# A change to a kernel

A Trainium2 kernel in raw Bass. Each change is traced through the code before it is run; then its result is given, and at the end why.

## The inputs

From the reference program:

~~~python
kernel_name = 'mk_dlrm_tower_d1_rec_r8_636a32'
~~~

The reference program's inputs, by name, type and shape:

~~~text
dense_ctx: float32 [512, 16]
ids: int32 [512, 27]
tbl_0: float32 [1250, 128]
tbl_1: float32 [12500, 128]
tbl_2: float32 [125000, 128]
tbl_3: float32 [1000, 128]
tbl_4: float32 [1000, 128]
tbl_5: float32 [1250, 128]
tbl_6: float32 [1250, 128]
tbl_7: float32 [1000, 128]
tbl_8: float32 [1000, 128]
tbl_9: float32 [1250, 128]
tbl_10: float32 [1250, 128]
tbl_11: float32 [12500, 128]
tbl_12: float32 [1000, 128]
tbl_13: float32 [1000, 128]
tbl_14: float32 [12500, 128]
tbl_15: float32 [12500, 128]
tbl_16: float32 [1000, 128]
tbl_17: float32 [1250, 128]
tbl_18: float32 [1250, 128]
tbl_19: float32 [1000, 128]
tbl_20: float32 [1000, 128]
tbl_21: float32 [1250, 128]
tbl_22: float32 [12500, 128]
tbl_23: float32 [1250, 128]
tbl_24: float32 [12500, 128]
tbl_25: float32 [1250, 128]
tbl_26: float32 [1000, 128]
W_top1: float32 [367, 512]
b_top1: float32 [512]
W_top2: float32 [512, 256]
b_top2: float32 [256]
W_top3: float32 [256, 1]
~~~

## The kernel

This version passes the check below.

~~~python
from contextlib import ExitStack
import concourse.bass as bass
from concourse import mybir
F32 = mybir.dt.float32
F32R = mybir.dt.float32r
I32 = mybir.dt.int32
U32 = mybir.dt.uint32
ALU = mybir.AluOpType
ACT = mybir.ActivationFunctionType
P = 128
QUAD = 32
QUADS = P // QUAD
BANK = 512
TGROUP = 4
EXACT_ROWS = 4096
ROWBUFS = 32
WARMUP = 5
WARM_AGAIN = 4
TABLEBUFS = 3
HOTBUFS = 16
HIGHS_FIRST = 4
HOTS_FIRST = 2
TILES = 4
PAIR = 2
HALVED = 2
LATE_TILES = 2
MOVED_SETS = ((1, 4), (5, 7), (8, 10))
SETS = ((3, 4), (7, 8), (12, 13), (16, 19), (20, 26))
PICKED = tuple(t for tables in SETS for t in tables)
def low_columns(features):
    return features - 1 - QUADS * TILES
def pair_place(lower, upper, features):
    low = low_columns(features)
    if upper > low:
        return (upper - low - 1) % QUADS, lower, (upper - low - 1) // QUADS
    j = [first <= upper <= last for first, last in MOVED_SETS].index(True)
    return j, moved_row(j, features) + lower, upper - MOVED_SETS[j][0]
def moved_row(j, features):
    return features - 1 if j == 0 else features - 1 - QUADS
def slot_order(features):
    return list(PICKED) + [t for t in range(features) if t not in PICKED]
def dlrm_tower(nc, ids, ids_picked, dense, picked, gathered, w1, b1, w2, b2, w3, out):
    K = len(picked)
    F = K + len(gathered)
    CHUNKS = ids.shape[1]
    DROWS, B = dense.shape[1:]
    D = gathered[0].shape[1]
    H1 = w1.shape[2]
    H2 = w2.shape[2]
    OB1, OB2 = H1 // P, H2 // P
    PR = 125
    NSETS = len(SETS)
    WHOLE = NSETS - HALVED
    WIDTH = [len(tables) for tables in SETS]
    FIRST = [sum(WIDTH[:p]) for p in range(NSETS)]
    PER_ROW = [picked[FIRST[p]].shape[0] // PR for p in range(NSETS)]
    HOT = [sum(PER_ROW[:p]) for p in range(NSETS + 1)]
    MOST = max(PER_ROW)
    SET_OF = [p for p in range(NSETS) for _ in range(WIDTH[p])]
    BLOCKS = P // QUADS
    REGION = 16
    REGIONS = BLOCKS // REGION
    assert D == P and B == CHUNKS * P == BANK and F <= QUAD - DROWS and OB1 == 4 and OB2 == 2
    assert min(PER_ROW) == MOST and max(WIDTH) <= PAIR and HOT[NSETS] - HOT[WHOLE] <= HOTBUFS and HALVED == 2
    assert all(picked[i].shape[0] == PR * PER_ROW[SET_OF[i]] <= EXACT_ROWS for i in range(K))
    LOW = low_columns(F)
    MOVED = moved_row(1, F)
    MOVES = len(MOVED_SETS)
    assert LOW == MOVED_SETS[-1][1] and CHUNKS == 4
    assert all(moved_row(j, F) + last <= QUAD for j, (first, last) in enumerate(MOVED_SETS))
    assert all(last - first + 1 <= (TILES if j == 0 else TILES - 1) for j, (first, last) in enumerate(MOVED_SETS))
    assert w1.shape[1] == TILES
    LATE = F - QUADS * LATE_TILES
    LATE_COLUMNS = F - LATE
    GROUP_STARTS = [K + n for n in (0, 3, 6, 9, 13, 17)]
    GROUPS = list(zip(GROUP_STARTS[:-1], GROUP_STARTS[1:]))
    NG = len(GROUPS)
    END = CHUNKS * NG - 1
    LASTC = CHUNKS - 1
    STAGED = LASTC - 1
    EARLY_GROUPS = LASTC * NG + sum(b <= LATE for a, b in GROUPS)
    HALF = TGROUP // 2
    WHILE_PICKING = (1, 3, 5, 6, 7)
    assert NG == 5 and LOW <= K and max(b - a for a, b in GROUPS) <= TGROUP and NSETS == 5
    assert GROUP_STARTS[NG] == F and LATE in GROUP_STARTS and GROUP_STARTS[NG - 1] == F - TGROUP
    assert BLOCKS * 2 * LATE_COLUMNS <= BANK
    with ExitStack() as ctx:
        def sb(name, shape, dt=F32, within=ctx):
            return within.enter_context(nc.sbuf_tensor(name, shape, dt))
        def ps(name, shape):
            return ctx.enter_context(nc.psum_tensor(name, shape, F32))
        def sem(name):
            return ctx.enter_context(nc.semaphore(name))
        idx = sb("idx", [P, CHUNKS, F - K], I32)
        rows = sb("rows", [P, ROWBUFS, D])
        with ExitStack() as loading:
            ids_int = sb("ids_int", [K, B], I32, within=loading)
        embT = sb("embT", [P, B, QUAD])
        pairs = sb("pairs", [P, CHUNKS, TILES, P])
        ident = sb("ident", [P, P])
        w3_sb = sb("w3_sb", [P, OB2])
        b1_sb = sb("b1_sb", [P, OB1])
        b2_sb = sb("b2_sb", [P, OB2])
        with ExitStack() as picking:
            table = sb("table", [PR, TABLEBUFS, MOST, D], within=picking)
            ids_f = sb("ids_f", [K, B], F32R, within=picking)
            chooser = sb("chooser", [K, K], F32R, within=picking)
            rownum = sb("rownum", [PR, MOST], within=picking)
            wanted = sb("wanted", [PR, 2, PAIR, B], within=picking)
            high = sb("high", [PR, 2, PAIR, MOST, D], F32R, within=picking)
            low = sb("low", [PR, 2, PAIR, MOST, D], F32R, within=picking)
            onehot = sb("onehot", [PR, HOTBUFS, PAIR, B], F32R, within=picking)
        w1_sb = sb("w1_sb", [P, TILES, H1])
        w2_sb = sb("w2_sb", [P, OB1, H2])
        stage = sb("stage", [LOW, 2, LOW, P])
        h1 = sb("h1", [P, 2, OB1, P])
        h2 = sb("h2", [P, 2, OB2, P])
        y_sb = sb("y_sb", [1, B])
        acc = ps("acc", [P, 4, BANK])
        wide = ps("wide", [P, 2, BANK])
        tp = ps("tp", [P, 2, TGROUP, P])
        s_ids = sem("s_ids")
        s_idsp = sem("s_idsp")
        s_w1 = sem("s_w1")
        s_w2 = sem("s_w2")
        s_small = sem("s_small")
        s_dense = sem("s_dense")
        s_y = sem("s_y")
        s_rownum = sem("s_rownum")
        s_table = [sem(f"s_table{i}") for i in range(TABLEBUFS)]
        s_gath = [[sem(f"s_gath{c}_{q}") for q in range(NG)] for c in range(CHUNKS)]
        s_zeroident = sem("s_zeroident")
        s_ident = sem("s_ident")
        s_cleared = sem("s_cleared")
        s_padded = sem("s_padded")
        s_idsf = sem("s_idsf")
        s_chooser = sem("s_chooser")
        s_spread = sem("s_spread")
        s_wanted = sem("s_wanted")
        s_onehot = sem("s_onehot")
        s_high = sem("s_high")
        s_low = sem("s_low")
        s_used = sem("s_used")
        s_half = sem("s_half")
        s_pickout = sem("s_pickout")
        s_halfout = sem("s_halfout")
        s_tp = sem("s_tp")
        s_emb = [sem(f"s_emb{i}") for i in range(2)]
        s_embend = [sem(f"s_embend_{e}") for e in ("dve", "act")]
        s_gram = sem("s_gram")
        s_pairs = [sem(f"s_pairs_{e}") for e in ("dve", "act")]
        s_stage = [sem(f"s_stage_{e}") for e in ("dve", "act")]
        s_lategram = sem("s_lategram")
        s_late = [sem(f"s_late_{e}") for e in ("dve", "act")]
        s_moved = [sem(f"s_moved{i}") for i in range(2)]
        s_h1 = sem("s_h1")
        s_h1out = [sem(f"s_h1out{i}") for i in range(2)]
        s_h2 = sem("s_h2")
        s_h2out = [sem(f"s_h2out{i}") for i in range(2)]
        s_yacc = sem("s_yacc")
        s_yout = sem("s_yout")
        def h1_order(c):
            return (0, 1, 2, 3) if c % 2 == 0 else (2, 3, 0, 1)
        def h1_bank(c, o):
            return tp[:, o, 0, :] if c == LASTC and o < 2 else acc[:, o, 0:P]
        def h2_bank(c, o):
            return h1_bank(c, h1_order(c)[o])
        def y_bank(c):
            return h2_bank(c, 0)[0:1]
        def h1_done(c, o):
            return c * OB1 + h1_order(c).index(o) + 1
        def h1_left(c, o):
            return 2 * c + h1_order(c).index(o) // 2 + 1
        def moved_count(c):
            return 16 * MOVES * (c // 2 + 1)
        def pick_bank(p, t):
            return PAIR * (p % 2) + t
        def half_done(p, half):
            return HALVED * half + p - WHOLE + 1
        def products(h, columns):
            return wide[:, h, 0:REGION * columns].rearrange("p (g n) -> p g n", g=REGION)
        def sample(c, s, g):
            return c * P + s * BLOCKS + g
        def of_sample(c, s, g, a, b):
            return embT[:, sample(c, s, g):sample(c, s, g) + 1, a:b].rearrange("d o t -> d (o t)")
        def row(c, t):
            return rows[:, (c * (F - K) + t - K) % ROWBUFS, :]
        def groups_before(n):
            c, t = n // (F - K), n % (F - K) + K
            return c * NG + sum(a <= t for a, b in GROUPS)
        def emb_out(copy, n):
            c, (a, b) = n // NG, GROUPS[n % NG]
            return copy(embT[:, c * P:(c + 1) * P, a:b], tp[:, n % 2, 0:b - a, :].rearrange("d t b -> d b t"))
        def end_out(copy, bank):
            a = F - TGROUP + HALF * bank
            return copy(embT[:, LASTC * P:(LASTC + 1) * P, a:a + HALF],
                        tp[:, bank, 0:HALF, :].rearrange("d t b -> d b t"))
        def columns_out(copy, c, h, s, rows_of, tiles, quadrants=range(QUADS)):
            b0 = s * BLOCKS + h * REGION
            for j in quadrants:
                last = copy(pairs[QUAD * j:QUAD * j + rows_of.shape[0], c, tiles, b0:b0 + REGION],
                            rows_of[:, :, j:j + QUADS * (tiles.stop - tiles.start - 1) + 1:QUADS]
                            .rearrange("p g r -> p r g"))
            return last
        def parted_out(copy, c, h, strips):
            for s in strips:
                found = products(h, F - 1)[QUAD * s:QUAD * s + F - 1]
                columns_out(copy, c, h, s, found[:, :, LOW:F - 1], slice(0, TILES), (0, QUADS - 1))
                columns_out(copy, c, h, s, found[0:MOVED, :, LOW:F - 1], slice(0, TILES - 1), range(1, QUADS - 1))
                last = columns_out(copy, c, h, s, found[:, :, LOW + QUADS * (TILES - 1):F - 1],
                                   slice(TILES - 1, TILES), range(1, QUADS - 1))
            return last
        def stage_out(copy, c, h, s, columns):
            b0 = s * BLOCKS + h * REGION
            return copy(stage[:, c % 2, :, b0:b0 + REGION],
                        products(h, columns)[QUAD * s:QUAD * s + LOW, :, 0:LOW].rearrange("p g r -> p r g"))
        def pairs_out(copy, c, h, strips):
            for s in strips:
                columns_out(copy, c, h, s, products(h, F - 1)[QUAD * s:QUAD * s + F - 1, :, LOW:F - 1], slice(0, TILES))
                last = stage_out(copy, c, h, s, F - 1)
            return last
        def early_out(copy, h, strips):
            for s in strips:
                last = columns_out(copy, LASTC, h, s, products(h, LATE - 1)[QUAD * s:QUAD * s + LATE - 1, :, LOW:LATE - 1],
                                   slice(0, TILES - LATE_TILES))
            return last
        def two_samples(u, g, a, b):
            b0 = LASTC * P + 2 * (u * BLOCKS + g)
            return embT[:, b0:b0 + 2, a:b]
        def late_out(copy, tiles, quadrants, strips):
            r0, r1 = tiles
            count = F - 1 if r1 == TILES else MOVED
            found = wide[:, 0, 0:BLOCKS * 2 * LATE_COLUMNS].rearrange("p (g u n) -> p g u n", u=2, n=LATE_COLUMNS)
            for s in strips:
                b0 = s // 2 * 2 * BLOCKS + s % 2
                for j in quadrants:
                    n = QUADS * (r0 - TILES + LATE_TILES) + j
                    last = copy(pairs[QUAD * j:QUAD * j + count, LASTC, r0:r1, b0:b0 + 2 * BLOCKS - 1:2],
                                found[QUAD * s:QUAD * s + count, :, s % 2, n:n + QUADS * (r1 - r0 - 1) + 1:QUADS]
                                .rearrange("p g r -> p r g"))
            return last
        block = ctx.enter_context(nc.Block())
        @block.sync
        def _(sp):
            def load_table(i):
                if i >= TABLEBUFS:
                    sp.wait_ge(s_low, i - TABLEBUFS + 1)
                k = PER_ROW[SET_OF[i]]
                rows_of = picked[i].rearrange("(p k) d -> p k d", k=k)
                cut = PR // 16 * 16
                for a, b in ((0, cut), (cut, PR)):
                    sp.dma_start(table[a:b, i % TABLEBUFS, 0:k, :], rows_of[a:b]).then_inc(s_table[i % TABLEBUFS], 16)
            sp.dma_start(idx[:, :, :], ids).then_inc(s_ids, 16)
            sp.dma_start(ids_int[:, :], ids_picked).then_inc(s_idsp, 16)
            for i in range(K):
                load_table(i)
            sp.dma_start(w3_sb[:, :], w3).then_inc(s_small, 16)
            sp.dma_start(b1_sb[:, :], b1).then_inc(s_small, 16)
            sp.dma_start(b2_sb[:, :], b2).then_inc(s_small, 16)
            sp.wait_ge(s_cleared, 1)
            for r in range(TILES):
                sp.dma_start(pairs[P - DROWS:P, :, r, :],
                             dense[r].rearrange("d (c b) -> d c b", c=CHUNKS)).then_inc(s_dense, 16)
            sp.wait_ge(s_low, K)
            sp.dma_start(w1_sb[:, :, :], w1).then_inc(s_w1, 16)
            sp.dma_start(w2_sb[:, :, :], w2).then_inc(s_w2, 16)
            def move(c):
                for j, (first, last) in enumerate(MOVED_SETS):
                    at = QUAD * j + moved_row(j, F)
                    sp.dma_start(pairs[at:at + last, c, 0:last - first + 1, :],
                                 stage[0:last, c % 2, first - 1:last, :]).then_inc(s_moved[c % 2], 16)
            def store_y(c):
                sp.wait_ge(s_yout, c + 1)
                sp.dma_start(out[c], y_sb[0:1, c * P:(c + 1) * P]).then_inc(s_y, 16)
            for c in range(CHUNKS):
                for e in range(2):
                    if c < STAGED:
                        sp.wait_ge(s_pairs[e], REGIONS * (c + 1))
                    else:
                        sp.wait_ge(s_stage[e], c - STAGED + 1)
                        if c < LASTC:
                            sp.wait_ge(s_pairs[e], REGIONS * c + 1)
                move(c)
            for c in range(CHUNKS):
                store_y(c)
            sp.wait_ge(s_y, 16 * CHUNKS)
        @block.gpsimd
        def _(pool):
            nc.gpsimd.iota(rownum[:, :], base=0, pattern=[[1, MOST]], channel_multiplier=MOST,
                           allow_small_or_imprecise_dtypes=True).then_inc(s_rownum, 1)
            nc.gpsimd.memset(ident[:, :], 0.0).then_inc(s_zeroident, 1)
            pool.wait_ge(s_zeroident, 1)
            nc.gpsimd.affine_select(out=ident[:, :], in_=ident[:, :], compare_op=ALU.not_equal, fill=1.0,
                                    base=0, pattern=[[-1, P]], channel_multiplier=1).then_inc(s_ident, 1)
            pool.wait_ge(s_ids, 16)
            for c in range(CHUNKS):
                for q, (a, b) in enumerate(GROUPS):
                    for t in range(a, b):
                        n = c * (F - K) + t - K
                        if n >= ROWBUFS:
                            pool.wait_ge(s_tp, groups_before(n - ROWBUFS))
                        pool.indirect_dma_start(
                            row(c, t), None, gathered[t - K],
                            bass.IndirectOffsetOnAxis(ap=idx[:, c, t - K:t - K + 1].bitcast(U32), axis=0),
                        ).then_inc(s_gath[c][q], 16)
        @block.tensor
        def _(pe):
            def spread(p):
                if p >= 1:
                    pe.wait_ge(s_wanted, p)
                for t in range(WIDTH[p]):
                    last = nc.tensor.matmul(wide[:, t, :], chooser[:, FIRST[p] + t:FIRST[p] + t + 1].to_broadcast([K, P]), ids_f[:, :],
                                            start=True, stop=True)
                last.then_inc(s_spread, 1)
            def pick(p):
                def times(part, t, k, start, stop):
                    return nc.tensor.matmul(acc[:, pick_bank(p, t), :], part[:, p % 2, t, k, :],
                                            onehot[:, (HOT[p] + k) % HOTBUFS, t, :], start=start, stop=stop)
                if p >= 2:
                    pe.wait_ge(s_pickout, p - 1)
                first = HIGHS_FIRST if p == 0 else 1
                for t in range(WIDTH[p]):
                    pe.wait_ge(s_high, FIRST[p] + t + 1)
                    for k in range(first):
                        if t == 0:
                            pe.wait_ge(s_onehot, HOT[p] + k + 1)
                        times(high, t, k, k == 0, False)
                if p == 0:
                    spread(1)
                for t in range(WIDTH[p]):
                    pe.wait_ge(s_low, FIRST[p] + t + 1)
                    for k in range(first):
                        last = times(low, t, k, False, False)
                        if t == WIDTH[p] - 1:
                            last.then_inc(s_used, 1)
                for k in range(first, PER_ROW[p]):
                    pe.wait_ge(s_onehot, HOT[p] + k + 1)
                    for t in range(WIDTH[p]):
                        times(high, t, k, False, False)
                        last = times(low, t, k, False, k == PER_ROW[p] - 1)
                    last.then_inc(s_used, 1)
            def pick_half(p, half, k0, k1):
                cols = slice(half * (B // 2), (half + 1) * (B // 2))
                if k0 == 0 and half == 0:
                    pe.wait_ge(s_pickout, p - 1)
                    for t in range(WIDTH[p]):
                        pe.wait_ge(s_high, FIRST[p] + t + 1)
                        pe.wait_ge(s_low, FIRST[p] + t + 1)
                if k0 == 0 and half == 1:
                    pe.wait_ge(s_halfout, half_done(p, 0))
                for k in range(k0, k1):
                    if half == 0:
                        pe.wait_ge(s_onehot, HOT[p] + k + 1)
                    for t in range(WIDTH[p]):
                        for part in (high, low):
                            last = nc.tensor.matmul(acc[:, pick_bank(p, t), cols], part[:, p % 2, t, k, :],
                                                    onehot[:, (HOT[p] + k) % HOTBUFS, t, cols],
                                                    start=(k == 0 and part is high),
                                                    stop=(k == PER_ROW[p] - 1 and part is low))
                if k1 == PER_ROW[p]:
                    last.then_inc(s_half, 1)
            def transposes(n):
                c, (a, b) = n // NG, GROUPS[n % NG]
                pe.wait_ge(s_gath[c][n % NG], 16 * (b - a))
                if n >= 2:
                    pe.wait_ge(s_emb[n % 2], n // 2)
                for t in range(a, b):
                    last = nc.tensor.transpose(tp[:, n % 2, t - a, :], row(c, t), ident[:, :])
                last.then_inc(s_tp, 1)
            def last_transposes():
                pe.wait_ge(s_gath[LASTC][NG - 1], 16 * TGROUP)
                for n in range(TGROUP):
                    bank = n // HALF
                    if n == HALF * bank:
                        pe.wait_ge(s_emb[bank], (END + 1 - bank) // 2)
                    last = nc.tensor.transpose(tp[:, bank, n % HALF, :], row(LASTC, F - TGROUP + n),
                                               ident[:, :])
                    if n == HALF * bank + HALF - 1:
                        last.then_inc(s_tp, 1)
            def gram(c, h, part):
                n = c * REGIONS + h
                columns = F - 1 if c < LASTC else LATE - 1
                groups = NG * (c + 1) if c < LASTC else EARLY_GROUPS
                if part == 0:
                    pe.wait_ge(s_halfout, HALVED * (c // 2 + 1))
                    for bank in range(2):
                        pe.wait_ge(s_emb[bank], (groups + 1 - bank) // 2)
                    if n >= 2:
                        for e in range(2):
                            pe.wait_ge(s_pairs[e], n - 1)
                for g in range(part * (REGION // 2), (part + 1) * (REGION // 2)):
                    for s in range(QUADS):
                        last = nc.tensor.matmul(products(h, columns)[QUAD * s:QUAD * s + columns, g, :],
                                                of_sample(c, s, h * REGION + g, 0, columns),
                                                of_sample(c, s, h * REGION + g, 1, columns + 1), start=True, stop=True)
                if part == 1:
                    last.then_inc(s_gram, 1)
            def late_gram(part):
                if part == 0:
                    pe.wait_ge(s_padded, 1)
                    for e in range(2):
                        pe.wait_ge(s_embend[e], 1)
                        pe.wait_ge(s_emb[e], (END + 1 - e) // 2)
                        pe.wait_ge(s_pairs[e], REGIONS * LASTC + 1)
                for g in range(part * (BLOCKS // 2), (part + 1) * (BLOCKS // 2)):
                    for u in range(QUADS // 2):
                        last = nc.tensor.matmul(wide[2 * QUAD * u:2 * QUAD * (u + 1), 0,
                                                     g * 2 * LATE_COLUMNS:(g + 1) * 2 * LATE_COLUMNS],
                                                two_samples(u, g, 0, QUAD).rearrange("d o t -> d (o t)"),
                                                two_samples(u, g, LATE, F), start=True, stop=True)
                if part == 1:
                    last.then_inc(s_lategram, 1)
            def layer1_tiles(c, o, tiles):
                for r in tiles:
                    last = nc.tensor.matmul(h1_bank(c, o), w1_sb[:, r, o * P:(o + 1) * P], pairs[:, c, r, :],
                                            start=(r == 0), stop=(r == TILES - 1))
                if r == TILES - 1:
                    last.then_inc(s_h1, 1)
            def bank_free(c, o):
                if c == 0:
                    pe.wait_ge(s_halfout, 2 * HALVED)
                    return
                before = h1_order(c - 1)
                if c == LASTC and o < 2:
                    pe.wait_ge(s_embend[o], 1)
                elif o == before[0]:
                    pe.wait_ge(s_yout, c)
                elif o == before[1]:
                    pe.wait_ge(s_h2out[1], c)
                else:
                    pe.wait_ge(s_h1out[o % 2], h1_left(c - 1, o))
            def layer1(c, blocks):
                pe.wait_ge(s_moved[c % 2], moved_count(c))
                if c == STAGED:
                    for e in range(2):
                        pe.wait_ge(s_pairs[e], REGIONS * (c + 1))
                for o in blocks:
                    bank_free(c, o)
                    layer1_tiles(c, o, range(TILES))
            def keep_busy(c, times):
                o = h1_order(c)[0]
                bank_free(c, o)
                for _ in range(times):
                    nc.tensor.matmul(h1_bank(c, o), ident[:, :], ident[:, :], start=True, stop=True)
            def layer2(c, steps=range(OB1)):
                order = h1_order(c)
                for n in steps:
                    i = order[n]
                    pe.wait_ge(s_h1out[i % 2], h1_left(c, i))
                    for o in range(OB2):
                        if n == 0 and o == 1:
                            pe.wait_ge(s_h1out[order[1] % 2], h1_left(c, order[1]))
                        last = nc.tensor.matmul(h2_bank(c, o), w2_sb[:, i, o * P:(o + 1) * P],
                                                h1[:, c % 2, i, :], start=(n == 0), stop=(n == OB1 - 1))
                        if n == OB1 - 1:
                            last.then_inc(s_h2, 1)
            def layer3(c):
                for i in range(OB2):
                    pe.wait_ge(s_h2out[i], c + 1)
                    last = nc.tensor.matmul(y_bank(c), w3_sb[:, i:i + 1], h2[:, c % 2, i, :],
                                            start=(i == 0), stop=(i == OB2 - 1))
                last.then_inc(s_yacc, 1)
            pe.wait_ge(s_ident, 1)
            for _ in range(WARMUP):
                nc.tensor.matmul(acc[:, 0, 0:P], ident[:, :], ident[:, :], start=True, stop=True)
            pe.wait_ge(s_chooser, 1)
            pe.wait_ge(s_idsf, 1)
            spread(0)
            for _ in range(WARM_AGAIN):
                nc.tensor.matmul(acc[:, 0, 0:P], ident[:, :], ident[:, :], start=True, stop=True)
            done = 0
            for p in range(WHOLE):
                if p >= 1:
                    spread(p + 1)
                pick(p)
                for n in range(done, WHILE_PICKING[p]):
                    transposes(n)
                done = WHILE_PICKING[p]
            spread(WHOLE + 1)
            a, b = WHOLE, WHOLE + 1
            pick_half(a, 0, 0, MOST)
            transposes(5)
            pick_half(b, 0, 0, MOST)
            transposes(6)
            pick_half(a, 1, 0, 2)
            transposes(7)
            pick_half(a, 1, 2, 4)
            gram(0, 0, 0)
            pick_half(a, 1, 4, 6)
            gram(0, 0, 1)
            pick_half(a, 1, 6, MOST)
            transposes(8)
            gram(0, 1, 0)
            pick_half(b, 1, 0, 2)
            transposes(9)
            gram(0, 1, 1)
            pick_half(b, 1, 2, 4)
            gram(1, 0, 0)
            pick_half(b, 1, 4, 6)
            gram(1, 0, 1)
            pick_half(b, 1, 6, MOST)
            gram(1, 1, 0)
            transposes(10)
            gram(1, 1, 1)
            pe.wait_ge(s_w1, 16)
            pe.wait_ge(s_small, 48)
            pe.wait_ge(s_dense, 16 * TILES)
            layer1(0, h1_order(0))
            transposes(11)
            pe.wait_ge(s_w2, 16)
            layer2(0)
            transposes(12)
            layer3(0)
            transposes(13)
            layer1(1, h1_order(1))
            transposes(14)
            layer2(1, (0, 1))
            gram(2, 0, 0)
            layer2(1, (2, 3))
            gram(2, 0, 1)
            transposes(15)
            gram(2, 1, 0)
            layer3(1)
            gram(2, 1, 1)
            transposes(16)
            keep_busy(2, 4)
            transposes(17)
            gram(3, 0, 0)
            gram(3, 0, 1)
            layer1(2, h1_order(2)[0:2])
            gram(3, 1, 0)
            layer1(2, h1_order(2)[2:4])
            transposes(18)
            gram(3, 1, 1)
            layer2(2, (0, 1))
            last_transposes()
            layer2(2, (2, 3))
            late_gram(0)
            late_gram(1)
            pe.wait_ge(s_moved[LASTC % 2], moved_count(LASTC))
            for e in range(2):
                pe.wait_ge(s_pairs[e], REGIONS * CHUNKS)
            for o in h1_order(LASTC):
                bank_free(LASTC, o)
                layer1_tiles(LASTC, o, range(TILES - LATE_TILES))
            for n in range(LATE_TILES):
                r = TILES - LATE_TILES + n
                for e in range(2):
                    pe.wait_ge(s_late[e], n + 1)
                for o in h1_order(LASTC):
                    layer1_tiles(LASTC, o, range(r, r + 1))
            layer2(LASTC)
            layer3(2)
            layer3(LASTC)
        @block.vector
        def _(dve):
            def one_hot(p, k):
                n = HOT[p] + k
                if n >= HOTBUFS:
                    dve.wait_ge(s_used, n - HOTBUFS + 1)
                nc.vector.tensor_scalar(onehot[:, n % HOTBUFS, 0:WIDTH[p], :], wanted[:, p % 2, 0:WIDTH[p], :],
                                        rownum[:, k:k + 1],
                                        None, ALU.is_equal).then_inc(s_onehot, 1)
            def split_low(i):
                p, t = SET_OF[i], i - FIRST[SET_OF[i]]
                k = PER_ROW[p]
                dve.wait_ge(s_high, i + 1)
                if p >= 2:
                    dve.wait_ge(s_used, HOT[p - 1])
                nc.vector.tensor_tensor(low[:, p % 2, t, 0:k, :], table[:, i % TABLEBUFS, 0:k, :],
                                        high[:, p % 2, t, 0:k, :].bitcast(F32), ALU.subtract).then_inc(s_low, 1)
            def transposed(n):
                dve.wait_ge(s_tp, n + 1)
                emb_out(nc.vector.tensor_copy, n).then_inc(s_emb[n % 2], 1)
            def gram_out(c, h):
                dve.wait_ge(s_gram, c * REGIONS + h + 1)
                if c >= 2 and h == 0:
                    dve.wait_ge(s_moved[c % 2], moved_count(c - 2))
                pairs_out(nc.vector.tensor_copy, c, h, (0, 1)).then_inc(s_pairs[0], 1)
            def staged(c, h):
                dve.wait_ge(s_gram, c * REGIONS + h + 1)
                for s in (0, 1):
                    last = stage_out(nc.vector.tensor_copy, c, h, s, F - 1)
                last.then_inc(s_stage[0], 1)
            def parted(c, h):
                parted_out(nc.vector.tensor_copy, c, h, (0, 1)).then_inc(s_pairs[0], 1)
            def early_stage(h):
                dve.wait_ge(s_gram, LASTC * REGIONS + h + 1)
                if h == 0:
                    dve.wait_ge(s_moved[LASTC % 2], moved_count(LASTC - 2))
                for s in (0, 1):
                    last = stage_out(nc.vector.tensor_copy, LASTC, h, s, LATE - 1)
                if h == REGIONS - 1:
                    last.then_inc(s_stage[0], 1)
            def early_columns(h):
                early_out(nc.vector.tensor_copy, h, (0, 1)).then_inc(s_pairs[0], 1)
            def late_part():
                dve.wait_ge(s_lategram, 1)
                late_out(nc.vector.tensor_copy, (TILES - LATE_TILES, TILES), (0, QUADS - 1), (0, 1))
                for r in range(TILES - LATE_TILES, TILES):
                    late_out(nc.vector.tensor_copy, (r, r + 1), range(1, QUADS - 1), (0, 1)).then_inc(s_late[0], 1)
            def h1_blocks(c, blocks):
                for o in blocks:
                    if o % 2 == 0:
                        dve.wait_ge(s_h1, h1_done(c, o))
                        nc.vector.tensor_scalar(h1[:, c % 2, o, :], h1_bank(c, o), b1_sb[:, o:o + 1], 0.0,
                                                ALU.add, ALU.max).then_inc(s_h1out[0], 1)
            def h2_block(c):
                dve.wait_ge(s_h2, c * OB2 + 1)
                nc.vector.tensor_scalar(h2[:, c % 2, 0, :], h2_bank(c, 0), b2_sb[:, 0:1], 0.0,
                                        ALU.add, ALU.max).then_inc(s_h2out[0], 1)
            def y_row(c):
                dve.wait_ge(s_yacc, c + 1)
                nc.vector.tensor_copy(y_sb[0:1, c * P:(c + 1) * P], y_bank(c)).then_inc(s_yout, 1)
            dve.wait_ge(s_ident, 1)
            nc.vector.tensor_copy(chooser[:, :], ident[0:K, 0:K]).then_inc(s_chooser, 1)
            dve.wait_ge(s_idsp, 16)
            nc.vector.tensor_copy(ids_f[:, :], ids_int[:, :]).then_inc(s_idsf, 1)
            nc.vector.memset(pairs[:, :, :, :], 0.0).then_inc(s_cleared, 1)
            nc.vector.memset(embT[:, LASTC * P:B, F:QUAD], 0.0).then_inc(s_padded, 1)
            dve.wait_ge(s_rownum, 1)
            for p in range(NSETS):
                dve.wait_ge(s_wanted, p + 1)
                hots_first = HIGHS_FIRST if p == 0 else HOTS_FIRST
                for k in range(hots_first):
                    one_hot(p, k)
                for t in range(WIDTH[p]):
                    split_low(FIRST[p] + t)
                for k in range(hots_first, PER_ROW[p]):
                    one_hot(p, k)
            transposed(6)
            transposed(7)
            dve.wait_ge(s_cleared, 1)
            dve.wait_ge(s_small, 48)
            gram_out(0, 0)
            transposed(9)
            gram_out(0, 1)
            gram_out(1, 0)
            transposed(10)
            gram_out(1, 1)
            h1_blocks(0, h1_order(0))
            h2_block(0)
            transposed(12)
            y_row(0)
            h1_blocks(1, h1_order(1))
            transposed(14)
            h2_block(1)
            gram_out(2, 0)
            staged(2, 1)
            y_row(1)
            transposed(16)
            parted(2, 1)
            early_stage(0)
            early_columns(0)
            h1_blocks(2, h1_order(2))
            transposed(18)
            early_stage(1)
            dve.wait_ge(s_tp, END + 1)
            end_out(nc.vector.tensor_copy, 0).then_inc(s_embend[0], 1)
            early_columns(1)
            h2_block(2)
            late_part()
            h1_blocks(LASTC, h1_order(LASTC))
            h2_block(LASTC)
            y_row(2)
            y_row(LASTC)
        @block.scalar
        def _(act):
            def split_high(i):
                p, t = SET_OF[i], i - FIRST[SET_OF[i]]
                k = PER_ROW[p]
                act.wait_ge(s_table[i % TABLEBUFS], 32 * (i // TABLEBUFS + 1))
                if p >= 2:
                    act.wait_ge(s_used, HOT[p - 1])
                nc.scalar.copy(high[:, p % 2, t, 0:k, :], table[:, i % TABLEBUFS, 0:k, :]).then_inc(s_high, 1)
            def wanted_out(p):
                act.wait_ge(s_spread, p + 1)
                if p >= 2:
                    act.wait_ge(s_onehot, HOT[p - 1])
                nc.scalar.copy(wanted[:, p % 2, 0:WIDTH[p], :], wide[0:PR, 0:WIDTH[p], :]).then_inc(s_wanted, 1)
            def picked_out(p):
                act.wait_ge(s_used, HOT[p + 1])
                bank = pick_bank(p, 0)
                nc.scalar.copy(embT[:, :, FIRST[p]:FIRST[p] + WIDTH[p]],
                               acc[:, bank:bank + WIDTH[p], :].rearrange("d t b -> d b t"),
                               ).then_inc(s_pickout, 1)
            def half_out(p, half):
                act.wait_ge(s_half, half_done(p, half))
                cols = slice(half * (B // 2), (half + 1) * (B // 2))
                bank = pick_bank(p, 0)
                nc.scalar.copy(embT[:, cols, FIRST[p]:FIRST[p] + WIDTH[p]],
                               acc[:, bank:bank + WIDTH[p], cols].rearrange("d t b -> d b t"),
                               ).then_inc(s_halfout, 1)
            def transposed(n):
                act.wait_ge(s_tp, n + 1)
                emb_out(nc.scalar.copy, n).then_inc(s_emb[n % 2], 1)
            def gram_out(c, h):
                act.wait_ge(s_gram, c * REGIONS + h + 1)
                if c >= 2 and h == 0:
                    act.wait_ge(s_moved[c % 2], moved_count(c - 2))
                pairs_out(nc.scalar.copy, c, h, (2, 3)).then_inc(s_pairs[1], 1)
            def staged(c, h):
                act.wait_ge(s_gram, c * REGIONS + h + 1)
                for s in (2, 3):
                    last = stage_out(nc.scalar.copy, c, h, s, F - 1)
                last.then_inc(s_stage[1], 1)
            def parted(c, h):
                parted_out(nc.scalar.copy, c, h, (2, 3)).then_inc(s_pairs[1], 1)
            def early_stage(h):
                act.wait_ge(s_gram, LASTC * REGIONS + h + 1)
                if h == 0:
                    act.wait_ge(s_moved[LASTC % 2], moved_count(LASTC - 2))
                for s in (2, 3):
                    last = stage_out(nc.scalar.copy, LASTC, h, s, LATE - 1)
                if h == REGIONS - 1:
                    last.then_inc(s_stage[1], 1)
            def early_columns(h):
                early_out(nc.scalar.copy, h, (2, 3)).then_inc(s_pairs[1], 1)
            def late_part():
                act.wait_ge(s_lategram, 1)
                late_out(nc.scalar.copy, (TILES - LATE_TILES, TILES), (0, QUADS - 1), (2, 3))
                for r in range(TILES - LATE_TILES, TILES):
                    late_out(nc.scalar.copy, (r, r + 1), range(1, QUADS - 1), (2, 3)).then_inc(s_late[1], 1)
            def h1_blocks(c, blocks):
                for o in blocks:
                    if o % 2 == 1:
                        act.wait_ge(s_h1, h1_done(c, o))
                        nc.scalar.activation(h1[:, c % 2, o, :], h1_bank(c, o), ACT.Relu,
                                             bias=b1_sb[:, o:o + 1]).then_inc(s_h1out[1], 1)
            def h2_block(c):
                act.wait_ge(s_h2, c * OB2 + 2)
                nc.scalar.activation(h2[:, c % 2, 1, :], h2_bank(c, 1), ACT.Relu,
                                     bias=b2_sb[:, 1:2]).then_inc(s_h2out[1], 1)
            wanted_out(0)
            for t in range(WIDTH[0]):
                split_high(t)
            wanted_out(1)
            for t in range(WIDTH[1]):
                split_high(FIRST[1] + t)
            done = 0
            for p in range(WHOLE):
                split_high(FIRST[p + 2])
                wanted_out(p + 2)
                for t in range(1, WIDTH[p + 2]):
                    split_high(FIRST[p + 2] + t)
                picked_out(p)
                for n in range(done, WHILE_PICKING[p]):
                    transposed(n)
                done = WHILE_PICKING[p]
            half_out(WHOLE, 0)
            transposed(5)
            half_out(WHOLE + 1, 0)
            act.wait_ge(s_cleared, 1)
            act.wait_ge(s_small, 48)
            half_out(WHOLE, 1)
            transposed(8)
            gram_out(0, 0)
            gram_out(0, 1)
            gram_out(1, 0)
            half_out(WHOLE + 1, 1)
            gram_out(1, 1)
            h1_blocks(0, h1_order(0))
            transposed(11)
            h2_block(0)
            transposed(13)
            h1_blocks(1, h1_order(1))
            h2_block(1)
            gram_out(2, 0)
            transposed(15)
            staged(2, 1)
            parted(2, 1)
            transposed(17)
            early_stage(0)
            early_columns(0)
            h1_blocks(2, h1_order(2))
            early_stage(1)
            act.wait_ge(s_tp, END + 2)
            end_out(nc.scalar.copy, 1).then_inc(s_embend[1], 1)
            early_columns(1)
            h2_block(2)
            late_part()
            h1_blocks(LASTC, h1_order(LASTC))
            h2_block(LASTC)
def kernel(**inputs):
    import numpy as np
    import concourse.bacc as bacc
    from concourse.bass_utils import run_bass_kernel_spmd
    ids, dense, w1 = inputs["ids"], inputs["dense_ctx"], inputs["W_top1"]
    B, F = ids.shape
    h1 = w1.shape[1]
    drows = dense.shape[1] // TILES
    order = slot_order(F)
    slot_of = {t: n for n, t in enumerate(order)}
    placed = np.zeros((QUADS, QUAD, TILES, h1), w1.dtype)
    pair = 0
    for t in range(F):
        for u in range(t + 1, F):
            lower, upper = sorted((slot_of[t], slot_of[u]))
            placed[pair_place(lower, upper, F)] = w1[pair]
            pair += 1
    placed[QUADS - 1, QUAD - drows:] = w1[pair:].reshape(TILES, drows, h1).transpose(1, 0, 2)
    K = len(PICKED)
    laid = {
        "ids": ids[:, order[K:]].reshape(B // P, P, F - K).transpose(1, 0, 2),
        "ids_picked": ids[:, order[:K]].T,
        "dense": dense.T.reshape(TILES, drows, B),
        "w1": placed.reshape(P, TILES, h1),
        "b1": inputs["b_top1"].reshape(-1, P).T,
        "w2": inputs["W_top2"].reshape(h1 // P, P, -1).transpose(1, 0, 2),
        "b2": inputs["b_top2"].reshape(-1, P).T,
        "w3": inputs["W_top3"].reshape(-1, P).T,
    }
    for t in range(F):
        laid[f"tbl_{t}"] = inputs[f"tbl_{t}"]
    nc = bacc.Bacc("TRN2", target_bir_lowering=False, num_devices=1)
    arrays, ap = {}, {}
    for name, a in laid.items():
        a = np.ascontiguousarray(a)
        arrays[f"in_{name}_dram"] = a
        ap[name] = nc.dram_tensor(f"in_{name}_dram", a.shape, mybir.dt.from_np(a.dtype), kind="ExternalInput").ap()
    out = nc.dram_tensor("out_y_dram", (B // P, 1, P), F32, kind="ExternalOutput").ap()
    tables = [ap[f"tbl_{t}"] for t in order]
    dlrm_tower(nc, ap["ids"], ap["ids_picked"], ap["dense"], tables[:K], tables[K:],
               ap["w1"], ap["b1"], ap["w2"], ap["b2"], ap["w3"], out)
    r = run_bass_kernel_spmd(nc, [arrays], core_ids=[0])
    return r.results[0]["out_y_dram"].reshape(B, 1)
~~~

## The check

Each version is built for the chip and then run in the instruction-level simulator with its race detector on. The run must end, and the outputs must be finite and agree with the reference within bounds. A version can fail by a data race, a semaphore race, a deadlock, NaN or inf, wrong values, a read of memory that it has not written, or a refusal by the build. The simulator fills memory that was never written with NaN and refuses most reads of bytes that still belong to an earlier tile. The race detector takes semaphore waits and drains, with what follows from them, as order. Queue order serves between TensorE's matmuls and transposes, except in the row-tile case below; on another engine it does not order a compute instruction's write after an earlier compute instruction's read, whatever the distance. It also counts as data races, when nothing orders them, two engines on one PSUM bank and 32-partition quadrant, reads included; two matmuls from different row tiles of one tiling mode into one bank and quadrant; and two Pool instructions in which different Q7 cores both read or both write the same 16 partitions, the cores being counted from each operand's start partition. A wait on an engine's compute instruction covers its earlier compute instructions. Most reads of SBUF or PSUM bytes last written under another tensor's name are refused, padding included.

## Change 1, to the kernel above

~~~diff
--- before.py
+++ after.py
@@ -80,6 +80,9 @@
     STAGED = LASTC - 1
     EARLY_GROUPS = LASTC * NG + sum(b <= LATE for a, b in GROUPS)
     HALF = TGROUP // 2
+    PER_BANK = BANK // (2 * (LATE - 1))
+    EARLY_PARTS = [(a, min(a + PER_BANK, BLOCKS)) for a in range(0, BLOCKS, PER_BANK)]
+    assert len(EARLY_PARTS) == 3
     WHILE_PICKING = (1, 3, 5, 6, 7)
     assert NG == 5 and LOW <= K and max(b - a for a, b in GROUPS) <= TGROUP and NSETS == 5
     assert GROUP_STARTS[NG] == F and LATE in GROUP_STARTS and GROUP_STARTS[NG - 1] == F - TGROUP
@@ -219,10 +222,25 @@
                 columns_out(copy, c, h, s, products(h, F - 1)[QUAD * s:QUAD * s + F - 1, :, LOW:F - 1], slice(0, TILES))
                 last = stage_out(copy, c, h, s, F - 1)
             return last
-        def early_out(copy, h, strips):
+        def early_bank(part):
+            return wide[:, part, :] if part < 2 else tp[:, 1, :, :].rearrange("p t b -> p (t b)")
+        def early_products(part, s, count):
+            g0, g1 = EARLY_PARTS[part]
+            found = early_bank(part)[:, 0:(g1 - g0) * 2 * (LATE - 1)].rearrange("p (g u n) -> p g u n", u=2, n=LATE - 1)
+            return found[QUAD * s:QUAD * s + count, :, s % 2, :]
+        def early_samples(part, s):
+            g0, g1 = EARLY_PARTS[part]
+            b0 = s // 2 * 2 * BLOCKS + s % 2
+            return slice(b0 + 2 * g0, b0 + 2 * g1 - 1, 2)
+        def early_stage_out(copy, part, s):
+            return copy(stage[:, LASTC % 2, :, early_samples(part, s)],
+                        early_products(part, s, LOW)[:, :, 0:LOW].rearrange("p g r -> p r g"))
+        def early_out(copy, part, strips):
             for s in strips:
-                last = columns_out(copy, LASTC, h, s, products(h, LATE - 1)[QUAD * s:QUAD * s + LATE - 1, :, LOW:LATE - 1],
-                                   slice(0, TILES - LATE_TILES))
+                found = early_products(part, s, LATE - 1)
+                for j in range(QUADS):
+                    last = copy(pairs[QUAD * j:QUAD * j + LATE - 1, LASTC, 0:TILES - LATE_TILES, early_samples(part, s)],
+                                found[:, :, LOW + j:LATE - 1:QUADS].rearrange("p g r -> p r g"))
             return last
         def two_samples(u, g, a, b):
             b0 = LASTC * P + 2 * (u * BLOCKS + g)
@@ -373,14 +391,17 @@
                     bank = n // HALF
                     if n == HALF * bank:
                         pe.wait_ge(s_emb[bank], (END + 1 - bank) // 2)
+                        if bank == 1:
+                            for e in range(2):
+                                pe.wait_ge(s_pairs[e], REGIONS * LASTC + 2)
                     last = nc.tensor.transpose(tp[:, bank, n % HALF, :], row(LASTC, F - TGROUP + n),
                                                ident[:, :])
                     if n == HALF * bank + HALF - 1:
                         last.then_inc(s_tp, 1)
             def gram(c, h, part):
                 n = c * REGIONS + h
-                columns = F - 1 if c < LASTC else LATE - 1
-                groups = NG * (c + 1) if c < LASTC else EARLY_GROUPS
+                columns = F - 1
+                groups = NG * (c + 1)
                 if part == 0:
                     pe.wait_ge(s_halfout, HALVED * (c // 2 + 1))
                     for bank in range(2):
@@ -395,6 +416,23 @@
                                                 of_sample(c, s, h * REGION + g, 1, columns + 1), start=True, stop=True)
                 if part == 1:
                     last.then_inc(s_gram, 1)
+            def early_gram(part):
+                if part == 0:
+                    for bank in range(2):
+                        pe.wait_ge(s_emb[bank], (EARLY_GROUPS + 1 - bank) // 2)
+                    pe.wait_ge(s_padded, 1)
+                if part < 2:
+                    for e in range(2):
+                        pe.wait_ge(s_pairs[e], REGIONS * (LASTC - 1) + part + 1)
+                g0, g1 = EARLY_PARTS[part]
+                columns = 2 * (LATE - 1)
+                for g in range(g0, g1):
+                    for u in range(QUADS // 2):
+                        last = nc.tensor.matmul(early_bank(part)[2 * QUAD * u:2 * QUAD * (u + 1),
+                                                                 (g - g0) * columns:(g - g0 + 1) * columns],
+                                                two_samples(u, g, 0, QUAD).rearrange("d o t -> d (o t)"),
+                                                two_samples(u, g, 1, LATE), start=True, stop=True)
+                last.then_inc(s_gram, 1)
             def late_gram(part):
                 if part == 0:
                     pe.wait_ge(s_padded, 1)
@@ -525,13 +563,12 @@
             transposes(16)
             keep_busy(2, 4)
             transposes(17)
-            gram(3, 0, 0)
-            gram(3, 0, 1)
+            early_gram(0)
+            early_gram(1)
+            early_gram(2)
             layer1(2, h1_order(2)[0:2])
-            gram(3, 1, 0)
+            transposes(18)
             layer1(2, h1_order(2)[2:4])
-            transposes(18)
-            gram(3, 1, 1)
             layer2(2, (0, 1))
             last_transposes()
             layer2(2, (2, 3))
@@ -539,7 +576,7 @@
             late_gram(1)
             pe.wait_ge(s_moved[LASTC % 2], moved_count(LASTC))
             for e in range(2):
-                pe.wait_ge(s_pairs[e], REGIONS * CHUNKS)
+                pe.wait_ge(s_pairs[e], REGIONS * LASTC + len(EARLY_PARTS))
             for o in h1_order(LASTC):
                 bank_free(LASTC, o)
                 layer1_tiles(LASTC, o, range(TILES - LATE_TILES))
@@ -584,16 +621,16 @@
                 last.then_inc(s_stage[0], 1)
             def parted(c, h):
                 parted_out(nc.vector.tensor_copy, c, h, (0, 1)).then_inc(s_pairs[0], 1)
-            def early_stage(h):
-                dve.wait_ge(s_gram, LASTC * REGIONS + h + 1)
-                if h == 0:
+            def early_stage(part):
+                dve.wait_ge(s_gram, LASTC * REGIONS + part + 1)
+                if part == 0:
                     dve.wait_ge(s_moved[LASTC % 2], moved_count(LASTC - 2))
                 for s in (0, 1):
-                    last = stage_out(nc.vector.tensor_copy, LASTC, h, s, LATE - 1)
-                if h == REGIONS - 1:
+                    last = early_stage_out(nc.vector.tensor_copy, part, s)
+                if part == len(EARLY_PARTS) - 1:
                     last.then_inc(s_stage[0], 1)
-            def early_columns(h):
-                early_out(nc.vector.tensor_copy, h, (0, 1)).then_inc(s_pairs[0], 1)
+            def early_columns(part):
+                early_out(nc.vector.tensor_copy, part, (0, 1)).then_inc(s_pairs[0], 1)
             def late_part():
                 dve.wait_ge(s_lategram, 1)
                 late_out(nc.vector.tensor_copy, (TILES - LATE_TILES, TILES), (0, QUADS - 1), (0, 1))
@@ -652,9 +689,12 @@
             parted(2, 1)
             early_stage(0)
             early_columns(0)
-            h1_blocks(2, h1_order(2))
+            early_stage(1)
+            early_stage(2)
+            early_columns(2)
+            h1_blocks(2, h1_order(2)[0:2])
             transposed(18)
-            early_stage(1)
+            h1_blocks(2, h1_order(2)[2:4])
             dve.wait_ge(s_tp, END + 1)
             end_out(nc.vector.tensor_copy, 0).then_inc(s_embend[0], 1)
             early_columns(1)
@@ -706,16 +746,16 @@
                 last.then_inc(s_stage[1], 1)
             def parted(c, h):
                 parted_out(nc.scalar.copy, c, h, (2, 3)).then_inc(s_pairs[1], 1)
-            def early_stage(h):
-                act.wait_ge(s_gram, LASTC * REGIONS + h + 1)
-                if h == 0:
+            def early_stage(part):
+                act.wait_ge(s_gram, LASTC * REGIONS + part + 1)
+                if part == 0:
                     act.wait_ge(s_moved[LASTC % 2], moved_count(LASTC - 2))
                 for s in (2, 3):
-                    last = stage_out(nc.scalar.copy, LASTC, h, s, LATE - 1)
-                if h == REGIONS - 1:
+                    last = early_stage_out(nc.scalar.copy, part, s)
+                if part == len(EARLY_PARTS) - 1:
                     last.then_inc(s_stage[1], 1)
-            def early_columns(h):
-                early_out(nc.scalar.copy, h, (2, 3)).then_inc(s_pairs[1], 1)
+            def early_columns(part):
+                early_out(nc.scalar.copy, part, (2, 3)).then_inc(s_pairs[1], 1)
             def late_part():
                 act.wait_ge(s_lategram, 1)
                 late_out(nc.scalar.copy, (TILES - LATE_TILES, TILES), (0, QUADS - 1), (2, 3))
@@ -772,8 +812,10 @@
             transposed(17)
             early_stage(0)
             early_columns(0)
+            early_stage(1)
+            early_stage(2)
+            early_columns(2)
             h1_blocks(2, h1_order(2))
-            early_stage(1)
             act.wait_ge(s_tp, END + 2)
             end_out(nc.scalar.copy, 1).then_inc(s_embend[1], 1)
             early_columns(1)
~~~

### Trace

1. The diff in order:
- Constants: `PER_BANK`, `EARLY_PARTS`, and an assert of 3 parts.
- Helpers: `early_bank` (wide banks 0 and 1, tp bank 1), `early_products`, `early_samples`, `early_stage_out` into `stage`, and a new `early_out` into `pairs`.
- `last_transposes`: an added wait on `s_pairs` before tp bank 1.
- `gram`: the case of chunk 3 removed.
- `early_gram`: two-sample matmuls reading `embT`, waiting on `s_emb`, `s_padded`, `s_pairs`, incrementing `s_gram`.
- PE order: three `early_gram` calls before `layer1(2, ...)`, and `transposes(18)` between its halves. The final `s_pairs` wait changes.
- Vector and Scalar: `early_stage` and `early_columns` by part, in the order 0, 0, 1, 2, 2, and 1 later.

2. Numbers. K = 10 and the last group start is K + 17, so F = 27. LOW = 10, LATE = 19, LATE_COLUMNS = 8, BLOCKS = 32. GROUPS are (10,13), (13,16), (16,19), (19,23), (23,27). END = 19 and EARLY_GROUPS = 15 + 3 = 18. `PER_BANK` = 512 // 36 = 14, so the parts are (0,14), (14,28), (28,32). The assert of 3 holds. The parts use 504, 504 and 144 fp32 columns, each within one 512-column bank.

3. Do the sample indices agree? The matmul for (u, g) takes samples 2(32u+g) and the next. Strip s reads u = s // 2, partition 32s and column half s % 2. `early_samples` starts at 64(s//2) + s%2 + 2·g0 with step 2. For s = 3, part 2: start 65 + 56 = 121, stop 65 + 63 = 128, giving 121, 123, 125, 127, four samples for four g. For s = 0, part 0: 0, 2, ..., 26, fourteen samples. The diagonal blocks match the mapping of `late_out`, and the stop stays within 128.

4. Column count in `early_out`: `LOW + j:LATE - 1:QUADS` is 10+j to 17 step 4, two columns for each j, matching tiles 0 and 1. The quadrants written are 18 rows from 32j, as before.

5. Bank reuse at the start. `early_gram(0)` waits `s_pairs[e]` ≥ 5, which is `gram_out(2, 0)`, the last reader of wide bank 0. `early_gram(1)` waits for 6, which is `parted(2, 1)`, issued after `staged(2, 1)` on each engine. For tp bank 1, `s_emb[1]` ≥ (18+1-1)//2 = 9 covers odd n through 17, so `transposed(17)` has read it. The removed wait on `s_halfout` was already met by PE in earlier grams. Closed.

6. Bank reuse at the end. `last_transposes` waits `s_pairs` ≥ 8 before bank 1. Increment 7 is `early_columns(0)` and 8 is `early_columns(2)`, which follows `early_stage(2)`. That covers every reader of tp bank 1. `late_gram` rewrites wide bank 0 after `s_pairs` ≥ 7, covering part 0. Bank 1 of wide is not rewritten afterwards. The final wait is 6 + 3 = 9, and `early_columns(1)` gives the ninth.

7. Could the new order deadlock? `early_gram(1)` needs `parted(2, 1)`, which Vector and Scalar reach after `staged(2, 1)` and transposes 16 and 17; PE issued those before. Scalar's `transposed(17)` precedes its part 0. `transposes(18)` needs `s_emb[0]` ≥ 9, from even n through 16. Vector does h1 block 0, `transposed(18)`, then block 2, and PE issues the same order. `move(3)` needs `s_stage` ≥ 2, given by `early_stage(2)` after `early_stage(1)` on the same engine. `move(3)` covers all three parts. No cycle appears.

8. `s_gram` values for chunk 3 are 7, 8, 9, and the waits ask 6 + part + 1. They are in order.

9. Operands of the new matmul. The stationary is `two_samples(u, g, 0, QUAD)`, that is `embT[:, b0:b0+2, 0:32]`, 64 columns. The moving operand is columns 1 to 18 of the same two samples, 36 columns. The 64-column output starts at partition 0 or 64, legal as in `late_gram`. The old `gram(3, ...)` had `of_sample(c, s, ..., 0, columns)` with 18 columns, so its stationary reached only table columns 0 to 17. The new one reaches 18 to 31 as well.

10. Who writes embT columns 0 to 31 for samples 384 to 511 before `early_gram(0)`?
- 0 to 9: `picked_out` and `half_out`, covered by earlier PE waits on `s_halfout`.
- 10 to 18: `emb_out` for n = 15, 16, 17, covered by `s_emb` at 9 and 9.
- 27 to 31: the memset `embT[:, LASTC * P:B, F:QUAD]`, covered by `s_padded`.
- 19 to 22: `transposed(18)`, which waits `s_tp` ≥ 19.
- 23 to 26: `end_out`, after `last_transposes`.

11. Can the last two happen earlier? PE issues `transposes(18)` after all of `early_gram(2)`, and `s_tp` 19 comes only from it. `last_transposes` is later still. So on every schedule columns 19 to 26 have not been written when `early_gram(0)` loads samples 384 and 385. No memset covers them: `s_padded` names F:QUAD only.

12. Could those bytes hold another tensor's data? `ids_int` was freed before `embT`. If `embT` reuses its place, the overlap is at most 2048 bytes per partition, or 16 samples of 128 bytes at the front, in chunk 0. Samples 384 onwards are outside it. The bytes were written by nothing, and the simulator holds NaN there.

13. Does the harm stay in unread rows? The unwritten stationary columns give output partitions 19 to 26 and 51 to 58 of each half. `early_products` reads at most 18 partitions from 32s, so those rows never reach `pairs` or `stage`, and final values would be right if the read were tolerated. But the matmul itself reads never-written memory, which the check counts as a failure.

14. Is it also a race? `transposed(18)` writes columns 19 to 22 after `s_tp` 19, posted by a later PE instruction than every `early_gram` matmul. The Trainium skill's TensorE page says matmuls complete in program order, so this write follows the reads. `end_out` is later again. The order is sound, and it is exactly what makes the read precede the write.

15. Weighing: banks, semaphores and indexing all close. One fault is certain on every schedule: the first matmul of `early_gram(0)` loads embT columns 19 to 26 before their only writers. It should be stopped as a read of unwritten memory. A NaN report is the near alternative, since the unwritten bytes hold NaN.

Verdict before the run: it reads memory that it has not written, or goes out of bounds (chance of passing: 5 in 100).

### Result

The version read memory that it had not written, or went out of bounds.

~~~text
RuntimeError: Attempt to read data for sbuf tensor embT (id: 9) accessed memory that's partially uninitialized
~~~

## Trying a fix

Steps 10 and 11 found this. The message's `embT` (id: 9) is the stationary of `early_gram(0)`, partially uninitialized in columns 19 to 26. The memset behind `s_padded` must start at `LATE`; narrowing the stationary would break the 32-partition strips.

~~~diff
--- before.py
+++ after.py
@@ -655,5 +655,5 @@
             nc.vector.tensor_copy(ids_f[:, :], ids_int[:, :]).then_inc(s_idsf, 1)
             nc.vector.memset(pairs[:, :, :, :], 0.0).then_inc(s_cleared, 1)
-            nc.vector.memset(embT[:, LASTC * P:B, F:QUAD], 0.0).then_inc(s_padded, 1)
+            nc.vector.memset(embT[:, LASTC * P:B, LATE:QUAD], 0.0).then_inc(s_padded, 1)
             dve.wait_ge(s_rownum, 1)
             for p in range(NSETS):
~~~

Zeros now fill columns 19 to 31 before `early_gram(0)`, which waits on `s_padded`. The new risk is a write race with `transposed(18)` and both `end_out` copies. They wait for `s_tp` 19, 20 and 21, posted by PE after its `s_padded` wait, so memset comes first. No tensor grows and no count changes. A second fault in the untested early parts remains possible, but their banks and counts close. Chance of passing: 91 in 100.

The patched version passed the check.

The pass confirms that the unwritten columns were the fault and that the later writers are ordered after the wider memset; the patched version was not run on a chip. The patch gives the bytes a writer before the read. No output depends on those bytes, since the product rows they feed are never read, so for the program's results the patch only quiets the check. It adds no wait and keeps all of the change, including the early order. Vector's memset covers 8 more columns of each chunk 3 sample.

## Why change 1 failed

The rule is the check's: a matmul operand must be written in full before it is read, whether or not the product rows it feeds are used. Before the change, `gram(3, ...)` passed `0, columns` with 18 columns, all written. `late_gram`, which does load all 32, waited on `s_padded`, `s_emb` and `s_embend`.

On a chip only the checker objects. The Trainium skill's TensorE page gives `lhsT.T @ rhs`, so stale stationary columns reach only output partitions 19 to 26 and 51 to 58 of each 64. `early_products` reads 18 partitions from each 32, and later `start=True` writes overwrite reused banks. Not run on a chip.

The trace in hindsight. Steps 9 to 11 decided it and hold. The run stopped at the read itself, which settles step 15's alternative of a NaN report. The bank and count claims of steps 5, 6 and 8 agree on recount (`s_pairs` 5, 6, 7, 8, 9; `s_gram` 7, 8, 9; `s_emb` 9 and 9), and the patched version keeps those lines and passes. Step 12 rests on assumed placement, stated with "If", and the verdict does not need it. One detail of step 7 is false: it says that Vector and Scalar reach `parted(2, 1)` after transposes 16 and 17. Vector reaches it after `transposed(16)`, while Scalar reaches it after `transposed(15)` and `staged(2, 1)`, before its `transposed(17)`. The step's conclusion that no cycle appears is unaffected, since PE issues both transposes before `early_gram(0)`.

To carry over. When a matmul operand's slice is widened, list who writes every added element before the first read. This check refuses the read even where the resulting output rows are never used.
